# A change to a kernel

A Trainium2 kernel in Tile for eight cores. Each change is traced through the code before it is run; then its result is given, and at the end why.

## The inputs

From the reference program:

~~~python
kernel_name = 'mk_flamingo_gated_d1_seqx_r4_957b65'
~~~

The reference program's inputs, by name, type and shape, before any split over the cores:

~~~text
x: bfloat16 [4, 512, 512]
ctx_2048: bfloat16 [4, 1601, 512]
g_xattn: bfloat16 [1]
g_ffn: bfloat16 [1]
L0_xattn_q_w: bfloat16 [512, 512]
L0_xattn_q_b: bfloat16 [512]
L0_xattn_k_w: bfloat16 [512, 512]
L0_xattn_k_b: bfloat16 [512]
L0_xattn_v_w: bfloat16 [512, 512]
L0_xattn_v_b: bfloat16 [512]
L0_xattn_k_img_w: bfloat16 [512, 512]
L0_xattn_k_img_b: bfloat16 [512]
L0_xattn_v_img_w: bfloat16 [512, 512]
L0_xattn_v_img_b: bfloat16 [512]
L0_xattn_o_w: bfloat16 [512, 512]
L0_xattn_o_b: bfloat16 [512]
L0_xattn_norm_q_w: bfloat16 [512]
L0_xattn_norm_k_w: bfloat16 [512]
L0_xattn_norm_k_img_w: bfloat16 [512]
L0_ffn_w_gate: bfloat16 [512, 8]
L0_ffn_w_gate_up: bfloat16 [8, 512, 512]
L0_ffn_w_down: bfloat16 [8, 256, 512]
L0_ffn_w_sh_gate_up: bfloat16 [512, 2048]
L0_ffn_w_sh_down: bfloat16 [1024, 512]
~~~

## The kernel

This version passes the check below. Parts that the changes do not touch are left out, as marked.

~~~python
import concourse.bass as bass
import concourse.tile as tile
from concourse import mybir
from concourse.libnrt import PhysicalAddress, get_dma_mask_from_physical
from concourse.masks import make_identity
from contextlib import ExitStack
F32 = mybir.dt.float32
BF = mybir.dt.bfloat16
AF = mybir.ActivationFunctionType
OP = mybir.AluOpType
H = 512
NH = 16
HD = 32
IMG = 257
TXTH = 672
QC = 128
NC = 2
E = 8
LIM = 76.0
NBO = 7
def input_shard_spec():
    return {
        "x": (("core_a", "core_b"), "hbm", None),
        "ctx_2048": (("core_a", "core_b"), None, None),
    }
def kernel(tc, ins, outs):
    nc = tc.nc
    out = outs[0]
    with ExitStack() as st:
# ... lines 30 to 53 stand in the diff
        ctx = ins["ctx_2048"][0]
        cn_ = pc.tile([128, 8, H], BF, name="cn", tag="big0")
        cn = cn_[:, 0:NBO, :]
        ident = pc.tile([128, 128], BF, name="ident")
        make_identity(nc, ident[:])
        nc.vector.memset(cn[:, NBO - 1, :], 0.0)
        wnat = {}
        def load_w(name, eng):
            nat = pc.tile([128, 4, 512], BF, name="wnat", tag=f"wgu{7 - len(wnat)}")
            eng.dma_start(out=nat[:], in_=ins[name][:, :].rearrange("(o p) c -> p o c", p=128))
            wnat[name] = nat
        names = ["L0_xattn_norm_k_w", "L0_xattn_k_b", "L0_xattn_norm_q_w", "L0_xattn_norm_k_img_w",
                 "L0_xattn_k_img_b", "L0_xattn_v_b", "L0_xattn_v_img_b"]
        NKW, KB, NQW, NKIW, KIB, VB, VIB = range(7)
        vrow = pc.tile([8, H], BF, name="vrow")
        gt = pc.tile([128, 2], BF, name="gt")
        qb_bc = pc.tile([128, H], BF, name="qb_bc")
        ob_bc = pc.tile([128, H], BF, name="ob_bc")
        xs = pc.tile([128, NC, H], BF, name="xs")
        for i, n in enumerate(names):
            nc.scalar.dma_start(out=vrow[i:i + 1, :], in_=ins[n][:].unsqueeze(0))
        nc.scalar.dma_start(out=qb_bc[:], in_=ins["L0_xattn_q_b"][:].partition_broadcast(128))
        nc.scalar.dma_start(out=xs[:], in_=ins["x"][0].rearrange("(t p) c -> p t c", p=128))
        load_w("L0_xattn_k_w", nc.sync)
        nc.sync.dma_start(out=cn[:, 1:6, :], in_=ctx[bass.ds(par * TXTH + IMG, 640), :].rearrange("(b p) c -> p b c", p=128))
        nc.sync.dma_start(out=cn[0:32, 6, :], in_=ctx[bass.ds(par * TXTH + IMG + 640, 32), :])
        load_w("L0_xattn_q_w", nc.sync)
        nc.sync.dma_start(out=cn[64:65, 6, :], in_=ctx[256:257, :])
        nc.sync.dma_start(out=cn[:, 0, :], in_=ctx[bass.ds(par * 128, 128), :])
        load_w("L0_xattn_v_w", nc.sync)
        load_w("L0_xattn_k_img_w", nc.sync)
        load_w("L0_xattn_v_img_w", nc.sync)
        load_w("L0_xattn_o_w", nc.sync)
        nc.gpsimd.dma_start(out=gt[:, 0:1], in_=ins["g_xattn"][:].partition_broadcast(128))
        nc.gpsimd.dma_start(out=gt[:, 1:2], in_=ins["g_ffn"][:].partition_broadcast(128))
# ... lines 89 to 97 stand in the diff
            for j in range(4):
                nc.gpsimd.memset(hs[j * 32:(j + 1) * 32, oc, oc * 4 + j:oc * 4 + j + 1], 1.0)
        V = pc.tile([128, NBO + 1, NH, 33], BF, name="V")
        nc.gpsimd.memset(V[:, 0:6, :, 32:33], 1.0)
        nc.gpsimd.memset(V[:, 6:8, :, :], 0.0)
        nc.gpsimd.memset(V[0:64, 6, :, 32:33], 1.0)
        nc.gpsimd.memset(V[64:65, 7, :, 32:33], 1.0)
        iota = pc.tile([128, E], F32, name="iota")
        nc.gpsimd.iota(iota[:], [[1, E]], base=0, channel_multiplier=0, allow_small_or_imprecise_dtypes=True)
        kk = pc.tile([128, 8, NH], F32, name="kk")
        nc.vector.memset(kk[:, 6:8, :], 0.0)
        sq_ = pc.tile([128, 4, 896], BF, name="sq", tag="big2")
        sq = sq_[:, :, 0:840]
        nc.vector.memset(sq[:, :, 800:840], 0.0)
        ssk = pc.tile([128, 8], F32, name="ssk")
        nc.vector.memset(ssk[:], 1.0)
        nlk = pc.tile([128, 1], F32, name="nlk")
        nc.vector.memset(nlk[:], 0.0)
        nlq = pc.tile([128, 1], F32, name="nlq")
        nc.vector.memset(nlq[:], 0.0)
        tg = pc.tile([128, NC], F32, name="tg")
        nc.scalar.activation(tg[:], gt[:], AF.Tanh)
        cnt = [0]
        def evict(out_, in_):
            cnt[0] += 1
            if cnt[0] % 2 == 0:
                nc.vector.tensor_copy(out_, in_)
            else:
                nc.scalar.copy(out_, in_)
# ... lines 127 to 140 stand in the diff
        def layernorm(dst, src):
            stats = small.tile([128, 6], F32, name="stats", tag="stats")
            nc.vector.bn_stats(stats[:], src)
            mv = small.tile([128, 2], F32, name="mv", tag="mv")
            nc.vector.bn_aggr(mv[:], stats[:])
            ve = small.tile([128, 1], F32, name="ve", tag="ve")
            nc.vector.tensor_scalar_add(ve[:], mv[:, 1:2], 1e-5)
            rs = small.tile([128, 1], F32, name="rs", tag="rs")
            rsqrt(rs[:], ve[:])
# ... lines 150 to 159 stand in the diff
        qsm = pc.tile([128, 4], F32, name="qsm")
        vbs = pc.tile([128, 4], F32, name="vbs")
        cT = pc.tile([128, 4, 1024], BF, name="cT", tag="big1")
        qss = pc.tile([128, NC, NH], F32, name="qss")
        def ctx_t(b):
            rows = 65 if b == 6 else 128
            t = tp_tile()
            for cc in range(4):
                nc.tensor.transpose(t[:, cc * 128:cc * 128 + rows], cn[0:rows, b, cc * 128:(cc + 1) * 128], ident[0:rows, 0:rows])
            evict(cT[:, :, b * 128:b * 128 + rows], t[:, 0:512].rearrange("p (c k) -> p c k", c=4)[:, :, 0:rows])
        def vectors():
            t = tp_tile()
            for oc in range(4):
# ... lines 173 to 189 stand in the diff
                for cc in range(4):
                    nc.tensor.matmul(kp[:, oc:oc + 1], w[:, cc, oc * 128:(oc + 1) * 128], cT[:, cc, 832:833],
# ... lines 192 to 199 stand in the diff
            for i, b in enumerate(blks):
                c0, rows = {6: (768, 32), 7: (768, 65)}.get(b, (b * 128, 128))
                for oc in range(4):
                    nc.tensor.matmul(ssp[0:rows, i * 16:(i + 1) * 16], sq[:, oc, c0:c0 + rows], hs[:, oc, :],
                                     start=first, stop=i == len(blks) - 1 and oc == 3, skip_group_check=True)
                    first = False
            parts, c0 = [], blks[0]
            n = len(blks) - 1
            parts.append((slice(0, 128), slice(c0, c0 + n), ssp[:, 0:n * 16].rearrange("p (b h) -> p b h", h=NH)))
            lr = slice(0, 32) if blks[-1] == 6 else slice(64, 65)
# ... lines 210 to 220 stand in the diff
            if i == 0:
                nc.vector.reduce_max(nrm[:, 0, :], kk[:].rearrange("p b h -> p h b"), axis=mybir.AxisListType.X)
            t = tp_tile()
            nc.tensor.transpose(t[0:NH, 0:128], nrm[:, i, :], ident[:])
            nc.vector.reduce_max(dst[0:NH, :], t[0:NH, 0:128], axis=mybir.AxisListType.X)
        def x_t(c):
            xn = small.tile([128, H], BF, name="xn", tag="xn")
            layernorm(xn[:], xs[:, c, :])
            t = tp_tile()
            for cc in range(4):
                nc.tensor.transpose(t[:, cc * 128:(cc + 1) * 128], xn[:, cc * 128:(cc + 1) * 128], ident[:])
            xnT = small.tile([128, 4, QC], BF, name="xnT", tag="aT")
            evict(xnT[:], t[:, 0:512].rearrange("p (c k) -> p c k", c=4))
            return xnT
# ... lines 235 to 243 stand in the diff
            nc.vector.tensor_scalar_add(ss[:], ss[:], 512e-6)
            rq = small.tile([128, 1], F32, name="rq", tag="rq")
            rsqrt(rq[:], ss[:])
            qn = small.tile([128, H], BF, name="qn", tag="attn")
            nc.vector.tensor_scalar_mul(qn[:], qf[:], rq[:])
            return qn
        def q_t(c, qn):
# ... lines 251 to 265 stand in the diff
            for oc in range(4):
                nc.tensor.matmul(qs_ps[:, 0:NH], sqq[:, oc, :], hs[:, oc, :], start=oc == 0, stop=oc == 3)
            nc.vector.tensor_copy(qss[:, c, :], qs_ps[:, 0:NH])
        def vproj(b, w):
            vp = pp_tile()
            n = 32 if b == 6 else 128
            for cc in range(4):
                nc.tensor.matmul(vp[0:n, :], cT[:, cc, b * 128:b * 128 + n], w[:, cc, :], start=cc == 0, stop=cc == 3)
            evict(V[0:n, b, :, 0:32], vp[0:n, :].rearrange("p (h d) -> p h d", h=NH))
        def vlone(w):
            vp = pp_tile()
# ... lines 277 to 291 stand in the diff
                self.acc, self.fresh, self.queue = {}, {}, []
            def unit(self, kind, g):
                bank, slot = self.banks(kind, g)
                if bank not in self.acc:
# ... lines 296 to 318 stand in the diff
        att0 = Attention(0, lambda kind, g: divmod(kind * 4 + g, 3), 3)
        with tc.manual_schedule(engines={mybir.EngineType.PE}):
            wkT = transpose_w("L0_xattn_k_w")
# ... lines 322 to 361 stand in the diff
                lambda: qsums(0, qT[0]),
                lambda: qsums(1, qT[1]),
# ... lines 364 to 383 stand in the diff
                pa_ = PhysicalAddress.from_phys(me ^ 1)
# ... lines 385 to 399 stand in the diff
        wg = pc.tile([128, 4, E], BF, name="wg")
        nc.sync.dma_start(out=wg[:], in_=ins["L0_ffn_w_gate"][:, :].rearrange("(c p) e -> p c e", p=128))
        nc.sync.dma_start(out=wsg[:], in_=ins["L0_ffn_w_sh_gate_up"][:, :].rearrange("(c p) f -> p c f", p=128))
        nc.sync.dma_start(out=wsd[:], in_=ins["L0_ffn_w_sh_down"][:, :].rearrange("(c p) f -> p c f", p=128))
        wgu = []
        for e in range(E):
            w = pc.tile([128, 4, 512], BF, name=f"wgu{e}", tag=f"wgu{e}")
            nc.sync.dma_start(out=w[:], in_=ins["L0_ffn_w_gate_up"][e].rearrange("(c p) f -> p c f", p=128))
            nc.sync.dma_start(out=wdn[:, e], in_=ins["L0_ffn_w_down"][e].rearrange("(c p) f -> p c f", p=128))
            wgu.append(w)
        def head_t(attn, aT, g):
            t = tb()
            nc.tensor.transpose(t[:, 0:128], attn[:, g * 128:(g + 1) * 128], ident[:])
# ... lines 413 to 422 stand in the diff
                n = 3 if i < 2 else 2
                rc = small.tile([128, 3, 4, 1], F32, name="rc", tag="rc")
                nc.vector.reciprocal(rc[:, 0:n], att0.acc[i][:, 0:n, :, 32:33])
                nc.vector.tensor_tensor(tmp[:, i * 3:i * 3 + n], att0.acc[i][:, 0:n, :, 0:32], rc[:, 0:n].broadcast_to([128, n, 4, HD]), OP.mult)
            attn = small.tile([128, H], BF, name="attn", tag="attn")
            nc.vector.tensor_add(attn[:].rearrange("p (g h d) -> p g h d", g=4, h=4), tmp[:, 0:4], tmp[:, 4:8])
            aT = small.tile([128, 4, QC], BF, name="aT", tag="aT")
            for g in range(4):
                head_t(attn, aT, g)
            return aT
        def attention1():
            attn = small.tile([128, H], BF, name="attn", tag="attn")
# ... lines 435 to 442 stand in the diff
                head_t(attn, aT, g)
            return aT
        def attention_safe(c):
            aT = small.tile([128, 4, QC], BF, name="aT", tag="aT")
            attn = small.tile([128, H], BF, name="attn", tag="attn")
# ... lines 448 to 459 stand in the diff
                    t = tb()
                    for j in range(4):
                        nc.tensor.transpose(t[:, j * 128:(j + 1) * 128], mr[:, j * 128:(j + 1) * 128], ident[:])
                    mq = small.tile([128, 4], F32, name="mq", tag="ls")
                    nc.vector.reduce_max(mq[:], t[:, 0:512].rearrange("p (j k) -> p j k", j=4), axis=mybir.AxisListType.X)
                    mb = small.tile([128, 4], BF, name="mb", tag="comb")
                    nc.vector.tensor_copy(mb[:], mq[:])
                    bc = sp()
                    for j in range(4):
                        nc.tensor.matmul(bc[:, j * 128:(j + 1) * 128], mb[:, j:j + 1].broadcast_to([128, 128]), ident[:], start=True, stop=True)
# ... lines 470 to 487 stand in the diff
                head_t(attn, aT, g)
            return aT
        def normalise(attn, acc, g):
            rc = small.tile([128, 3, 4, 1], F32, name="rc", tag="rc")
            nc.vector.reciprocal(rc[:, 0:2], acc[:, 0:2, :, 32:33])
            tmp = pc.tile([128, 2, 4, HD], F32, name="tmp", tag="tmp9")
            nc.vector.tensor_tensor(tmp[:], acc[:, 0:2, :, 0:32], rc[:, 0:2].broadcast_to([128, 2, 4, HD]), OP.mult)
            nc.vector.tensor_add(attn[:, g * 128:(g + 1) * 128].rearrange("p (h d) -> p h d", h=4), tmp[:, 0], tmp[:, 1])
        def chain(c, aT):
            o = sp()
            for cc in range(4):
                nc.tensor.matmul(o[:], aT[:, cc, :], woT[:, cc, :], start=cc == 0, stop=cc == 3)
            xb = small.tile([128, H], F32, name="xb", tag="xb")
            nc.vector.scalar_tensor_tensor(xb[:], ob_bc[:], tg[:, 0:1], xs[:, c], OP.mult, OP.add)
            x1 = small.tile([128, H], F32, name="x1", tag="x1")
            nc.vector.scalar_tensor_tensor(x1[:], o[:], tg[:, 0:1], xb[:], OP.mult, OP.add)
            hn = small.tile([128, H], BF, name="hn", tag="xn")
            layernorm(hn[:], x1[:])
            t = tb()
            for cc in range(4):
                nc.tensor.transpose(t[:, cc * 128:(cc + 1) * 128], hn[:, cc * 128:(cc + 1) * 128], ident[:])
            hT = small.tile([128, 4, QC], BF, name="hT", tag="hT")
            nc.vector.tensor_copy(hT[:], t[:, 0:512].rearrange("p (c k) -> p c k", c=4))
            lg = sp()
            for cc in range(4):
                nc.tensor.matmul(lg[:, 0:E], hT[:, cc, :], wg[:, cc, :], start=cc == 0, stop=cc == 3)
            ls = small.tile([128, E], F32, name="ls", tag="ls")
# ... lines 515 to 522 left out
            w12 = small.tile([128, 2], F32, name="w12", tag="w12")
            nc.scalar.activation(w12[:, 0:1], d[:], AF.Tanh, scale=0.5)
            nc.vector.tensor_scalar(w12[:, 1:2], w12[:, 0:1], -0.25, 0.25, OP.mult, OP.add)
            nc.vector.tensor_scalar(w12[:, 0:1], w12[:, 0:1], 0.25, 0.25, OP.mult, OP.add)
            cb = small.tile([128, 2, E], F32, name="cb", tag="cb")
            for i in range(2):
                nc.vector.tensor_scalar(cb[:, i], iota[:], mf[:, i:i + 1], w12[:, i:i + 1], OP.is_equal, OP.mult)
            comb = small.tile([128, E], BF, name="comb", tag="comb")
            nc.vector.tensor_add(comb[:], cb[:, 0], cb[:, 1])
            wb = small.tile([128, E, QC], BF, name="wb", tag="wb")
            for half in range(2):
                wp = sp()
                for e in range(4):
                    nc.tensor.matmul(wp[:, e * 128:(e + 1) * 128], comb[:, half * 4 + e:half * 4 + e + 1].broadcast_to([128, 128]), ident[:],
                                     start=True, stop=True)
                nc.vector.tensor_copy(wb[:, half * 4:half * 4 + 4, :], wp[:].rearrange("p (e k) -> p e k", e=4))
            return x1, hT, wb
        units = [("s", i) for i in range(4)] + [("e", e) for e in range(E)]
# ... lines 541 to 547 stand in the diff
                            lhsT = wgu[i][:, cc, fc * 128:(fc + 1) * 128]
                        else:
                            f0 = (fc // 2) * 1024 + (i * 2 + fc % 2) * 128
                            lhsT = wsg[:, cc, f0:f0 + 128]
                        nc.tensor.matmul(gu[:, fc * QC:(fc + 1) * QC], lhsT, hT[:, cc, :], start=cc == 0, stop=cc == 3, skip_group_check=True)
                th = fpool.tile([128, 2 * QC], F32, name="th", tag="th")
                nc.scalar.activation(th[:], gu[:, 0:2 * QC], AF.Tanh, scale=0.5)
                sg = fpool.tile([128, 2 * QC], F32, name="sg", tag="sg")
                nc.vector.scalar_tensor_tensor(sg[:], th[:], 1.0, gu[:, 0:2 * QC], OP.add, OP.mult)
                act = fpool.tile([128, 2, QC], BF, name="act", tag="act")
                if kd == "e":
                    a0 = fpool.tile([128, 2, QC], BF, name="a0", tag="a0")
                    nc.vector.tensor_mul(a0[:].rearrange("p f q -> p (f q)"), gu[:, 2 * QC:], sg[:])
                    nc.vector.tensor_tensor(act[:], a0[:], wb[:, i:i + 1, :].broadcast_to([128, 2, QC]), OP.mult)
                else:
                    nc.vector.scalar_tensor_tensor(act[:].rearrange("p f q -> p (f q)"), sg[:], 0.5, gu[:, 2 * QC:], OP.mult, OP.mult)
                for fc in range(2):
                    wd = wdn[:, i, fc, :] if kd == "e" else wsd[:, i * 2 + fc, :]
                    nc.tensor.matmul(facc[:], act[:, fc, :], wd, start=ui == 0 and fc == 0, stop=ui == len(units) - 1 and fc == 1)
                yield
            mine = small.tile([128, H], BF, name="mine", tag="mine")
            nc.vector.scalar_tensor_tensor(mine[:], facc[:], tg[:, 1:2], x1[:], OP.mult, OP.add)
            return mine
        ov = out[:, :, :].rearrange("b s h -> (b s) h").rearrange("(r t p) h -> p r t h", r=8, p=128)
        def gather(c, mine, extra=False):
            every = pc.tile([128, 8, H], BF, name=f"every{c}", tag=f"big{c}")
            with tc.collective(replica_groups=groups, shared_outs=[every[:]] + ([nallq[:]] if extra else []), sems=2 if extra else 1) as cc_:
                if extra:
                    cc_.remote_dma_broadcast_einops(nallq[:], nlq[:], remote_sem=cc_.sems[1], repeat="R p f -> S p R f")
                cc_.remote_dma_broadcast_einops(every[:], mine[:], remote_sem=cc_.sems[0], repeat="R p f -> S p R f")
                if extra:
                    cc_.wait_inc(cc_.sems[1], 16, acquire=[nallq[:]])
                cc_.wait_inc(cc_.sems[0], 16, acquire=[every[:]])
            nc.sync.dma_start(out=ov[:, :, c], in_=every[:])
        def run(gen):
            try:
                while True:
                    next(gen)
            except StopIteration as stop:
                return stop.value
        a0 = attention0_rest()
        second = attention1()
        ch0 = chain(0, a0)
        first = ffn(0, *ch0)
        step = 0
        while True:
            try:
                next(second)
            except StopIteration as stop:
# ... lines 597 to 603 stand in the diff
        bnd = pc.tile([128, 2], F32, name="bnd")
        nc.vector.reduce_max(bnd[:, 0:1], nallk[:, :, 0], axis=mybir.AxisListType.X)
        nc.vector.reduce_max(bnd[:, 1:2], nallq[:, :, 0], axis=mybir.AxisListType.X)
        bprod = pc.tile([128, 1], BF, name="bprod")
        nc.vector.tensor_mul(bprod[:], bnd[:, 0:1], bnd[:, 1:2])
        t = tb()
        nc.tensor.transpose(t[0:1, 0:128], bprod[:], ident[:])
        bmax = pc.tile([1, 1], F32, name="bmax")
        nc.vector.reduce_max(bmax[:], t[0:1, 0:128], axis=mybir.AxisListType.X)
        flag = pc.tile([1, 1], mybir.dt.int32, name="flag")
        nc.vector.tensor_scalar(flag[:], bmax[:], LIM * LIM, None, OP.is_gt)
        m1 = run(ffn(1, *ch1))
        gather(1, m1)
        unsafe = nc.values_load(flag[0:1, 0:1], min_val=0, max_val=1)
        with tc.If(unsafe != 0):
            for c in range(NC):
                a = attention_safe(c)
                gather(c, run(ffn(c, *chain(c, a))))
~~~

## The check

Each version is built for the chip and then run in the instruction-level simulator with its race detector on. The run must end, and the outputs must be finite and agree with the reference within bounds. A version can fail by a data race, a semaphore race, a deadlock, NaN or inf, wrong values, a read of memory that it has not written, or a refusal by the build. The simulator fills memory that was never written with NaN and refuses most reads of bytes that still belong to an earlier tile. Tile gives a tile its slot at its first write; tiles of one tag take their slots in the order in which the code first writes them, while other ready work may be reordered; a deadlock over slots is found when the kernel is built.

## Change 1, to the kernel above

~~~diff
--- before.py
+++ after.py
@@ -30,24 +30,33 @@
         pc = st.enter_context(tc.tile_pool(name="const", bufs=1))
         wtp = st.enter_context(tc.tile_pool(name="wtp", bufs=3))
         small = st.enter_context(tc.tile_pool(name="small", bufs=2))
-        ppool = st.enter_context(tc.tile_pool(name="pp", bufs=6))
+        ppool = st.enter_context(tc.tile_pool(name="pp", bufs=4))
         fpool = st.enter_context(tc.tile_pool(name="ff", bufs=2))
-        ps = st.enter_context(tc.tile_pool(name="ps", bufs=4, space=bass.MemoryType.PSUM))
+        ps = st.enter_context(tc.tile_pool(name="ps", bufs=2, space=bass.MemoryType.PSUM))
         pa = st.enter_context(tc.tile_pool(name="pa", bufs=1, space=bass.MemoryType.PSUM))
+        half = []
+        def s_half():
+            if not half:
+                t = ps.tile([128, 2, 512], F32, name="s", tag="s")
+                half.extend([t[:, 1], t[:, 0]])
+            return half.pop()
+        cctr = [0]
         def sp():
-            return ps.tile([128, 512], F32, name="s", tag="s")
+            cctr[0] += 1
+            return pa.tile([128, 512], F32, name="gu", tag=f"acc{1 + cctr[0] % 2}")
         def tb():
-            return ps.tile([128, 1024], BF, name="tb", tag="s")
+            cctr[0] += 1
+            return pa.tile([128, 1024], BF, name="tb", tag=f"acc{1 + cctr[0] % 2}")
         tctr = [0]
-        slots = [(ps, "s"), (pa, "acc0"), (ps, "s"), (pa, "acc1"), (ps, "s"), (pa, "acc2"), (ps, "s"), (pa, "facc")]
+        slots = ["s", "acc0", "s", "acc1", "s", "acc2", "s", "facc"]
+        def pp_tile():
+            tag = slots[tctr[0] % len(slots)]
+            tctr[0] += 1
+            if tag == "s":
+                return s_half()
+            return pa.tile([128, 512], F32, name="pp", tag=tag)[:]
         def tp_tile():
-            pool, tag = slots[tctr[0] % len(slots)]
-            tctr[0] += 1
-            return pool.tile([128, 1024], BF, name="tb", tag=tag)
-        def pp_tile():
-            pool, tag = slots[tctr[0] % len(slots)]
-            tctr[0] += 1
-            return pool.tile([128, 512], F32, name="pp", tag=tag)
+            return pp_tile().bitcast(BF)
         pid = nc.sync.partition_id()
         par = pid % 2
         groups = [list(range(8))]
@@ -89,9 +98,10 @@
         nc.gpsimd.dma_start(out=ob_bc[:], in_=ins["L0_xattn_o_b"][:].partition_broadcast(128))
         negh = pc.tile([128, 16], F32, name="negh")
         nc.vector.memset(negh[:], -0.5)
-        qbd = [pc.tile([128, 4, 4 * QC], BF, name=f"qbd{c}") for c in range(NC)]
-        for c in range(NC):
-            nc.gpsimd.memset(qbd[c][:], 0.0)
+        qbt = [pc.tile([128, 4, 4 * QC], BF, name=f"qbt{c}") for c in range(NC)]
+        qbi = [pc.tile([128, 4, 4 * QC], BF, name=f"qbi{c}") for c in range(NC)]
+        for t_ in qbt + qbi:
+            nc.gpsimd.memset(t_[:], 0.0)
         hs = pc.tile([128, 4, NH], BF, name="hs")
         nc.gpsimd.memset(hs[:], 0.0)
         for oc in range(4):
@@ -127,14 +137,14 @@
         def transpose_w(name):
             nat = wnat[name]
             wT = wtp.tile([128, 4, H], BF, name="wT", tag="wT")
-            for half in range(2):
+            for hf in range(2):
                 t = tp_tile()
-                tv = t[:].rearrange("p (c o k) -> p c o k", c=2, o=4)
+                tv = t.rearrange("p (c o k) -> p c o k", c=2, o=4)
                 for cc in range(2):
                     for oc in range(4):
-                        c0 = (half * 2 + cc) * 128
+                        c0 = (hf * 2 + cc) * 128
                         nc.tensor.transpose(tv[:, cc, oc], nat[:, oc, c0:c0 + 128], ident[:])
-                evict(wT[:, half * 2:half * 2 + 2, :], t[:].rearrange("p (c o) -> p c o", c=2))
+                evict(wT[:, hf * 2:hf * 2 + 2, :], t.rearrange("p (c o) -> p c o", c=2))
             return wT
         def rsqrt(out_, in_, p0=0):
             nc.gpsimd.tensor_tensor(out_, in_, negh[p0:p0 + in_.shape[0], 0:in_.shape[-1]], op=OP.pow)
@@ -150,10 +160,17 @@
             nc.vector.tensor_scalar(dst, src, mv[:, 0:1], rs[:], OP.subtract, OP.mult)
         kT = pc.tile([128, 4, 800], BF, name="kT")
         nc.vector.memset(kk[:, 0:6, :], 0.0)
-        kM = pc.tile([128, 4, 66], BF, name="kM")
-        rk = pc.tile([128, 8], F32, name="rk")
-        rkp = pc.tile([128, 8], F32, name="rkp")
+        kMt = pc.tile([128, 4, 66], BF, name="kMt")
+        kMi = pc.tile([128, 4, 66], BF, name="kMi")
+        nc.gpsimd.memset(kMt[:], 0.0)
+        nc.gpsimd.memset(kMi[:], 0.0)
+        ones = pc.tile([128, 128], BF, name="ones")
+        nc.gpsimd.memset(ones[:], 1.0)
+        half1 = pc.tile([128, 336], F32, name="half1")
+        nc.gpsimd.memset(half1[:], -0.5)
         rk2 = pc.tile([128, 8], F32, name="rk2")
+        qst = pc.tile([128, 4], F32, name="qst")
+        qsi = pc.tile([128, 4], F32, name="qsi")
         nrm = pc.tile([128, 2, NH], BF, name="nrm")
         vcol = pc.tile([128, 4, 8], F32, name="vcol")
         qsc = pc.tile([128, 4], F32, name="qsc")
@@ -173,17 +190,29 @@
                 nc.tensor.transpose(t[:, oc * 8:oc * 8 + 7], vrow[0:7, oc * 128:(oc + 1) * 128], ident[0:7, 0:7])
             nc.vector.tensor_copy(vcol[:, :, 0:7], t[:, 0:32].rearrange("p (o v) -> p o v", v=8)[:, :, 0:7])
             nc.vector.tensor_scalar_mul(qsc[:], vcol[:, :, NQW], float(512.0 / (32.0 ** 0.5)))
+            nc.vector.tensor_mul(qst[:], qsc[:], vcol[:, :, NKW])
+            nc.vector.tensor_mul(qsi[:], qsc[:], vcol[:, :, NKIW])
             nc.vector.tensor_max(qsm[:], vcol[:, :, NKW], vcol[:, :, NKIW])
             nc.vector.scalar_tensor_tensor(qsm[:], vcol[:, :, NKW], -1.0, qsm[:], OP.mult, OP.max)
             nc.vector.scalar_tensor_tensor(qsm[:], vcol[:, :, NKIW], -1.0, qsm[:], OP.mult, OP.max)
+            nc.vector.tensor_mul(qsm[:], qsm[:], qsc[:])
             nc.vector.tensor_add(vbs[:], vcol[:, :, VB], vcol[:, :, VIB])
-        def kproj(w, bi, wi, oc, c0, n):
-            kp = pp_tile()
-            for cc in range(4):
-                nc.tensor.matmul(kp[:, 0:n], w[:, cc, oc * 128:(oc + 1) * 128], cT[:, cc, c0:c0 + n], start=cc == 0, stop=cc == 3)
-            bias = vcol[:, oc, bi:bi + 1]
-            nc.scalar.activation(sq[:, oc, c0:c0 + n], kp[:, 0:n], AF.Square, bias=bias)
-            nc.vector.tensor_scalar(kT[:, oc, c0:c0 + n], kp[:, 0:n], bias, vcol[:, oc, wi:wi + 1], OP.add, OP.mult)
+        def key_scale(c0, n):
+            ss = pp_tile()
+            for oc in range(4):
+                nc.tensor.matmul(ss[:, 0:n], ones[:], sq[:, oc, c0:c0 + n], start=oc == 0, stop=oc == 3)
+            se = small.tile([128, 336], F32, name="se", tag="se")
+            nc.vector.tensor_scalar_add(se[:, 0:n], ss[:, 0:n], 512e-6)
+            rkb = small.tile([128, 336], F32, name="rkb", tag="rkb")
+            nc.gpsimd.tensor_tensor(rkb[:, 0:n], se[:, 0:n], half1[:, 0:n], op=OP.pow)
+            return rkb
+        def kproj(w, bi, oc, c0, n, kp):
+            for cc in range(4):
+                nc.tensor.matmul(kp, w[:, cc, oc * 128:(oc + 1) * 128], cT[:, cc, c0:c0 + n], start=cc == 0, stop=cc == 3, skip_group_check=True)
+            nc.scalar.activation(sq[:, oc, c0:c0 + n], kp, AF.Square, bias=vcol[:, oc, bi:bi + 1])
+        def kstore(bi, kps, rkb, c0, n):
+            for oc in range(4):
+                nc.vector.scalar_tensor_tensor(kT[:, oc, c0:c0 + n], kps[oc], vcol[:, oc, bi:bi + 1], rkb[:, 0:n], OP.add, OP.mult)
         def klone(w):
             kp = pp_tile()
             for oc in range(4):
@@ -192,8 +221,11 @@
                                      start=cc == 0, stop=cc == 3, skip_group_check=True)
             kb = small.tile([128, 4], F32, name="kb", tag="mq")
             nc.vector.tensor_add(kb[:], kp[:, 0:4], vcol[:, :, KIB])
-            nc.vector.tensor_mul(kM[:, :, 64], kb[:], vcol[:, :, NKIW])
             nc.vector.tensor_mul(sq[:, :, 832], kb[:], kb[:])
+            return kb
+        def klone_store(kb):
+            rkb = key_scale(832, 1)
+            nc.vector.tensor_scalar_mul(kMi[:, :, 64], kb[:], rkb[:, 0:1])
         def ksums(blks):
             ssp = pp_tile()
             first = True
@@ -210,11 +242,8 @@
             parts.append((lr, slice(blks[-1], blks[-1] + 1), ssp[lr, n * 16:(n + 1) * 16].rearrange("p (b h) -> p b h", h=NH)))
             for r, cs, src in parts:
                 nc.vector.reduce_sum(ssk[r, cs], src, axis=mybir.AxisListType.X)
-            for r, cs, src in parts:
                 nc.vector.tensor_scalar_add(ssk[r, cs], ssk[r, cs], 512e-6)
-                rsqrt(rk[r, cs], ssk[r, cs], r.start)
-            for r, cs, src in parts:
-                nc.vector.tensor_mul(rk2[r, cs], rk[r, cs], rk[r, cs])
+                nc.vector.reciprocal(rk2[r, cs], ssk[r, cs])
                 w = cs.stop - cs.start
                 nc.vector.tensor_tensor(kk[r, cs, :], src, rk2[r, cs].unsqueeze(2).broadcast_to([r.stop - r.start, w, NH]), OP.mult)
         def norm_max(i, dst):
@@ -235,9 +264,9 @@
         def qproj(c, xnT, wqT):
             q_ps = pp_tile()
             for cc in range(4):
-                nc.tensor.matmul(q_ps[:], xnT[:, cc, :], wqT[:, cc, :], start=cc == 0, stop=cc == 3)
+                nc.tensor.matmul(q_ps, xnT[:, cc, :], wqT[:, cc, :], start=cc == 0, stop=cc == 3)
             qf = small.tile([128, H], F32, name="qf", tag="xb")
-            nc.vector.tensor_add(qf[:], q_ps[:], qb_bc[:])
+            nc.vector.tensor_add(qf[:], q_ps, qb_bc[:])
             ss = small.tile([128, 1], F32, name="ss", tag="ss")
             junk = small.tile([128, H], BF, name="junk", tag="xn")
             nc.scalar.activation(junk[:], qf[:], AF.Square, accum_out=ss[:])
@@ -251,15 +280,17 @@
             t = tp_tile()
             for oc in range(4):
                 nc.tensor.transpose(t[:, oc * 128:(oc + 1) * 128], qn[:, oc * 128:(oc + 1) * 128], ident[:])
-            qT = small.tile([128, 4, QC], BF, name="qT", tag="hT")
-            nc.vector.tensor_tensor(qT[:], t[:, 0:512].rearrange("p (o k) -> p o k", o=4), qsc[:].unsqueeze(2).broadcast_to([128, 4, QC]), OP.mult)
-            for j in range(4):
-                sl = slice(j * 32, (j + 1) * 32)
-                nc.vector.tensor_copy(qbd[c][sl, :, j * QC:(j + 1) * QC], qT[sl])
-            return qT
-        def qsums(c, qT):
-            qw = small.tile([128, 4, QC], F32, name="qw", tag="x1")
-            nc.vector.tensor_tensor(qw[:], qT[:], qsm[:].unsqueeze(2).broadcast_to([128, 4, QC]), OP.mult)
+            tv = t[:, 0:512].rearrange("p (o k) -> p o k", o=4)
+            for qb, w, eng in ((qbt, qst, nc.vector), (qbi, qsi, nc.gpsimd)):
+                qT = small.tile([128, 4, QC], BF, name="qT", tag="hT")
+                nc.vector.tensor_tensor(qT[:], tv, w[:].unsqueeze(2).broadcast_to([128, 4, QC]), OP.mult)
+                for j in range(4):
+                    sl = slice(j * 32, (j + 1) * 32)
+                    eng.tensor_copy(qb[c][sl, :, j * QC:(j + 1) * QC], qT[sl])
+            qw = small.tile([128, 4, QC], BF, name="qw", tag="qw")
+            nc.vector.tensor_tensor(qw[:], tv, qsm[:].unsqueeze(2).broadcast_to([128, 4, QC]), OP.mult)
+            return qw
+        def qsums(c, qw):
             sqq = small.tile([128, 4, QC], BF, name="sqq", tag="wb")
             nc.scalar.activation(sqq[:], qw[:], AF.Square)
             qs_ps = pp_tile()
@@ -277,15 +308,16 @@
             for cc in range(4):
                 nc.tensor.matmul(vp[0:65, :], cT[:, cc, 768:833], w[:, cc, :], start=cc == 0, stop=cc == 3)
             nc.scalar.copy(V[64:65, 7, :, 0:32], vp[64:65, :].rearrange("p (h d) -> p h d", h=NH))
-        for t_ in (rk, rkp):
-            nc.vector.memset(t_[:], 1.0)
         kTp = pc.tile([128, 4, 800], BF, name="kTp")
         Vp = pc.tile([128, NBO, NH, 33], BF, name="Vp")
-        rkm = pc.tile([128, 1], F32, name="rkm")
-        own = {b: (kT, [(V, b, int(b == 0))], rk[:, b:b + 1], 128, b) for b in range(6)}
-        partner = {b: (kTp, [(Vp, b, int(b == 0))], rkp[:, b:b + 1], 128, b) for b in range(6)}
-        mixed = (kM, [(V, 6, 0), (V, 7, 1)], rkm[0:65, :], 65, 0)
+        own = {b: ([(kT, qbt if b else qbi)], [(V, b, int(b == 0))], 128, b) for b in range(6)}
+        partner = {b: ([(kTp, qbt if b else qbi)], [(Vp, b, int(b == 0))], 128, b) for b in range(6)}
+        mixed = ([(kMt, qbt), (kMi, qbi)], [(V, 6, 0), (V, 7, 1)], 65, 0)
         blocks = list(own.values()) + list(partner.values()) + [mixed]
+        def scores(dst, blk, g, c):
+            ks, vl, rows, b = blk
+            for i, (kt, qb) in enumerate(ks):
+                nc.tensor.matmul(dst, kt[:, g, b * 128:b * 128 + rows], qb[c][:, g, :], start=i == 0, stop=i == len(ks) - 1)
         class Attention:
             def __init__(self, c, banks, lag):
                 self.c, self.banks, self.lag = c, banks, lag
@@ -296,23 +328,29 @@
                     self.acc[bank] = pa.tile([128, 3, 4, 33], F32, name="acc", tag=f"acc{bank % 3}")
                     self.fresh[bank] = True
                 return bank, self.acc[bank][:, slot]
-            def step(self, blk, g, last=False):
-                kt, vl, sc, rows, b = blk
-                sc_ps = sp()
-                nc.tensor.matmul(sc_ps[0:rows, :], kt[:, g, b * 128:b * 128 + rows], qbd[self.c][:, g, :], start=True, stop=True)
-                P = ppool.tile([128, 4 * QC], BF, name="P", tag="P")
-                nc.scalar.activation(P[0:rows, :], sc_ps[0:rows, :], AF.Exp, scale=sc)
-                self.queue.append((P, vl, rows, g, last))
+            def step(self, todo, last=False):
+                rows = todo[0][0][2]
+                if len(todo) == 2:
+                    sc_ps = ps.tile([128, 2, 512], F32, name="s", tag="s")
+                else:
+                    sc_ps = s_half().unsqueeze(1)
+                n = len(todo)
+                for i, (blk, g) in enumerate(todo):
+                    scores(sc_ps[0:rows, i], blk, g, self.c)
+                P = ppool.tile([128, 2, 4 * QC], BF, name="P", tag="P")
+                nc.scalar.activation(P[0:rows, 0:n], sc_ps[0:rows, 0:n], AF.Exp)
+                self.queue.append((P, todo, last))
                 if len(self.queue) > self.lag:
                     self.pv()
             def pv(self):
-                P, vl, rows, g, last = self.queue.pop(0)
-                for vt, vb, kind in vl:
-                    bank, acc = self.unit(kind, g)
-                    for j in range(4):
-                        nc.tensor.matmul(acc[:, j, :], P[0:rows, j * QC:(j + 1) * QC], vt[0:rows, vb, g * 4 + j, :],
-                                         start=self.fresh[bank], stop=last, skip_group_check=True)
-                        self.fresh[bank] = False
+                P, todo, last = self.queue.pop(0)
+                for i, ((ks, vl, rows, b), g) in enumerate(todo):
+                    for vt, vb, kind in vl:
+                        bank, acc = self.unit(kind, g)
+                        for j in range(4):
+                            nc.tensor.matmul(acc[:, j, :], P[0:rows, i, j * QC:(j + 1) * QC], vt[0:rows, vb, g * 4 + j, :],
+                                             start=self.fresh[bank], stop=last, skip_group_check=True)
+                            self.fresh[bank] = False
             def flush(self):
                 while self.queue:
                     self.pv()
@@ -322,40 +360,62 @@
             for b in [1, 2, 3, 4, 5, 6]:
                 ctx_t(b)
             vectors()
-            for c0 in (128, 464):
-                for oc in range(4):
-                    kproj(wkT, KB, NKW, oc, c0, 336)
+            kA = [pp_tile()[:, 0:336] for _ in range(4)]
+            for oc in range(4):
+                kproj(wkT, KB, oc, 128, 336, kA[oc])
+            kB = []
+            for oc in range(2):
+                kB.append(pp_tile()[:, 0:336])
+                kproj(wkT, KB, oc, 464, 336, kB[oc])
+            rkb = key_scale(128, 336)
+            kstore(KB, kA, rkb, 128, 336)
+            for oc in range(2, 4):
+                kB.append(pp_tile()[:, 0:336])
+                kproj(wkT, KB, oc, 464, 336, kB[oc])
             wqT = transpose_w("L0_xattn_q_w")
+            rkb = key_scale(464, 336)
+            kstore(KB, kB, rkb, 464, 336)
             xnT = [x_t(0), None]
             qn = [qproj(0, xnT[0], wqT), None]
-            ksums([1, 2, 3, 4, 5, 6])
+            wvT = transpose_w("L0_xattn_v_w")
             xnT[1] = x_t(1)
-            wvT = transpose_w("L0_xattn_v_w")
             ctx_t(0)
+            qT = [None, None]
+            vproj(1, wvT)
+            qT[0] = q_t(0, qn[0])
             qn[1] = qproj(1, xnT[1], wqT)
-            qT = [None, None]
-            qT[0] = q_t(0, qn[0])
-            vproj(1, wvT)
-            slots[:] = [(pa, "facc"), (ps, "s")]
+            vproj(2, wvT)
+            slots[:] = ["facc", "s"]
             hold = {}
             def late_t(key, name):
                 hold[key] = transpose_w(name)
             def late_q(c):
                 qT[c] = q_t(c, qn[c])
+            def late_ki():
+                kp = pp_tile()
+                hold["kp"] = [kp[:, oc * 128:(oc + 1) * 128] for oc in range(4)]
+                for oc in range(4):
+                    kproj(hold["ki"], KIB, oc, 0, 128, hold["kp"][oc])
+            def late_ks():
+                rkb = key_scale(0, 128)
+                kstore(KIB, hold["kp"], rkb, 0, 128)
+            def late_kl():
+                hold["kb"] = klone(hold["ki"])
             fill = [
+                lambda: vproj(3, wvT),
                 lambda: late_t("ki", "L0_xattn_k_img_w"),
-                lambda: vproj(2, wvT),
-                lambda: [kproj(hold["ki"], KIB, NKIW, oc, 0, 128) for oc in (0, 1)],
-                lambda: [kproj(hold["ki"], KIB, NKIW, oc, 0, 128) for oc in (2, 3)],
-                lambda: klone(hold["ki"]),
-                lambda: vproj(3, wvT),
-                lambda: ksums([0, 7]),
                 lambda: vproj(4, wvT),
+                late_ki,
                 lambda: late_t("vi", "L0_xattn_v_img_w"),
+                late_ks,
                 lambda: vproj(5, wvT),
+                late_kl,
                 lambda: vproj(6, wvT),
+                lambda: klone_store(hold["kb"]),
                 lambda: vproj(0, hold["vi"]),
                 lambda: vlone(hold["vi"]),
+                lambda: ksums([1, 2, 3, 4, 5, 6]),
+                lambda: ksums([0, 7]),
                 lambda: norm_max(0, nlk),
                 lambda: late_q(1),
                 lambda: late_t("o", "L0_xattn_o_w"),
@@ -364,20 +424,19 @@
             ]
             for b in (1, 2, 3, 4, 5, 0):
                 for g in range(4):
-                    att0.step(own[b], g)
+                    att0.step([(own[b], g)])
                     if fill:
                         fill.pop(0)()
             nc.vector.tensor_max(nrm[:, 1, :], qss[:, 0, :], qss[:, 1, :])
             norm_max(1, nlq)
             woT = hold["o"]
-        nc.vector.tensor_copy(kM[:, :, 0:32], kT[:, :, 768:800])
+        nc.vector.tensor_copy(kMt[:, :, 0:32], kT[:, :, 768:800])
         nallk = pc.tile([128, 8, 1], F32, name="nallk")
         nallq = pc.tile([128, 8, 1], F32, name="nallq")
-        with tc.collective(replica_groups=groups, shared_outs=[kTp[:], Vp[:], rkp[:], nallk[:]], sems=4) as cc_:
+        with tc.collective(replica_groups=groups, shared_outs=[kTp[:], Vp[:], nallk[:]], sems=3) as cc_:
             pairs = [
                 (0, kTp[:].rearrange("p b k -> p (b k)"), kT[:].rearrange("p b k -> p (b k)")),
-                (1, rkp[:], rk[:]),
-                (2, Vp[:].rearrange("p b h d -> p (b h d)"), V[:, 0:NBO].rearrange("p b h d -> p (b h d)")),
+                (1, Vp[:].rearrange("p b h d -> p (b h d)"), V[:, 0:NBO].rearrange("p b h d -> p (b h d)")),
             ]
             for arm in tc.SwitchCoreId([mybir.EngineType.Pool], n=128):
                 me = int(arm) % 128
@@ -385,15 +444,12 @@
                 mask = get_dma_mask_from_physical(me, me ^ 1)
                 for i, dst, src in pairs:
                     cc_.remote_dma(dst, src, remote_sem=cc_.sems[i], pid=pa_.pnc, routing_id=pa_.rid, dma_engine_mask=mask)
-            cc_.remote_dma_broadcast_einops(nallk[:], nlk[:], remote_sem=cc_.sems[3], repeat="R p f -> S p R f")
-            cc_.wait_inc(cc_.sems[3], 16, acquire=[nallk[:]])
-            for (i, dst, src), tl in zip(pairs, (kTp, rkp, Vp)):
+            cc_.remote_dma_broadcast_einops(nallk[:], nlk[:], remote_sem=cc_.sems[2], repeat="R p f -> S p R f")
+            cc_.wait_inc(cc_.sems[2], 16, acquire=[nallk[:]])
+            for (i, dst, src), tl in zip(pairs, (kTp, Vp)):
                 cc_.wait_inc(cc_.sems[i], 16, acquire=[tl[:]])
-        nc.vector.tensor_copy(kM[:, :, 32:64], kTp[:, :, 768:800])
+        nc.vector.tensor_copy(kMt[:, :, 32:64], kTp[:, :, 768:800])
         nc.vector.tensor_copy(V[32:64, 6, :, :], Vp[0:32, 6, :, :])
-        nc.vector.tensor_copy(rkm[0:32, :], rk[0:32, 6:7])
-        nc.vector.tensor_copy(rkm[32:64, :], rkp[0:32, 6:7])
-        nc.vector.tensor_copy(rkm[64:65, :], rk[64:65, 7:8])
         wdn = pc.tile([128, E, 2, 512], BF, name="wdn")
         wsg = pc.tile([128, 4, 2048], BF, name="wsg")
         wsd = pc.tile([128, 8, 512], BF, name="wsd")
@@ -413,10 +469,10 @@
             nc.vector.tensor_scalar_add(aT[:, g, :], t[:, 0:128], vbs[:, g:g + 1])
         def attention0_rest():
             for b in (1, 2, 3, 4, 5, 0):
-                for g in range(4):
-                    att0.step(partner[b], g)
-            for g in range(4):
-                att0.step(mixed, g, last=True)
+                for g in (0, 2):
+                    att0.step([(partner[b], g), (partner[b], g + 1)])
+            for g in (0, 2):
+                att0.step([(mixed, g), (mixed, g + 1)], last=True)
             att0.flush()
             tmp = pc.tile([128, 9, 4, HD], F32, name="tmp9", tag="tmp9")
             for i in range(3):
@@ -435,8 +491,8 @@
             aT = small.tile([128, 4, QC], BF, name="aT", tag="aT")
             att = Attention(1, lambda kind, g: (3 * g, kind), 2)
             for g in range(4):
-                for i, blk in enumerate(blocks):
-                    att.step(blk, g, last=i == len(blocks) - 1)
+                for i in range(0, len(blocks), 2):
+                    att.step([(blk, g) for blk in blocks[i:i + 2]], last=i == len(blocks) - 1)
                     yield
                 att.flush()
                 normalise(attn, att.acc[3 * g], g)
@@ -448,12 +504,13 @@
             for g in range(4):
                 m = pc.tile([128, 2, 512], F32, name="m", tag="big2")
                 nc.vector.memset(m[:], -3.0e38)
-                for bi, (kt, vl, sc, rows, b) in enumerate(blocks):
-                    s = sp()
-                    nc.tensor.matmul(s[0:rows, :], kt[:, g, b * 128:b * 128 + rows], qbd[c][:, g, :], start=True, stop=True)
+                for blk in blocks:
+                    vl, rows = blk[1], blk[2]
+                    s = s_half()
+                    scores(s[0:rows, :], blk, g, c)
                     parts = [(slice(0, 64), 0), (slice(64, 65), 1)] if len(vl) == 2 else [(slice(0, 128), vl[0][2])]
                     for sl, kind in parts:
-                        nc.vector.scalar_tensor_tensor(m[sl, kind, :], s[sl, :], sc[sl], m[sl, kind, :], OP.mult, OP.max)
+                        nc.vector.tensor_tensor(m[sl, kind, :], s[sl, :], m[sl, kind, :], OP.max)
                 for kind in range(2):
                     mr = ppool.tile([128, 512], BF, name="mr", tag="P")
                     nc.vector.tensor_copy(mr[:], m[:, kind, :])
@@ -470,18 +527,19 @@
                     nc.vector.tensor_copy(m[:, kind, :], bc[:])
                 acc = pa.tile([128, 3, 4, 33], F32, name="acc", tag="acc0")
                 first = True
-                for bi, (kt, vl, sc, rows, b) in enumerate(blocks):
-                    s = sp()
-                    nc.tensor.matmul(s[0:rows, :], kt[:, g, b * 128:b * 128 + rows], qbd[c][:, g, :], start=True, stop=True)
-                    P = ppool.tile([128, 4 * QC], BF, name="P", tag="P")
+                for bi, blk in enumerate(blocks):
+                    vl, rows = blk[1], blk[2]
+                    s = s_half()
+                    scores(s[0:rows, :], blk, g, c)
+                    P = ppool.tile([128, 2, 4 * QC], BF, name="P", tag="P")
                     sh = small.tile([128, 512], F32, name="sh", tag="xb")
                     parts = [(slice(0, 64), 0), (slice(64, 65), 1)] if len(vl) == 2 else [(slice(0, 128), vl[0][2])]
                     for sl, kind in parts:
-                        nc.vector.scalar_tensor_tensor(sh[sl, :], s[sl, :], sc[sl], m[sl, kind, :], OP.mult, OP.subtract)
-                    nc.scalar.activation(P[0:rows, :], sh[0:rows, :], AF.Exp)
+                        nc.vector.tensor_tensor(sh[sl, :], s[sl, :], m[sl, kind, :], OP.subtract)
+                    nc.scalar.activation(P[0:rows, 0], sh[0:rows, :], AF.Exp)
                     for j in range(4):
                         for vt, vb, kind in vl:
-                            nc.tensor.matmul(acc[:, kind, j, :], P[0:rows, j * QC:(j + 1) * QC], vt[0:rows, vb, g * 4 + j, :],
+                            nc.tensor.matmul(acc[:, kind, j, :], P[0:rows, 0, j * QC:(j + 1) * QC], vt[0:rows, vb, g * 4 + j, :],
                                              start=first, stop=bi == len(blocks) - 1, skip_group_check=True)
                             first = False
                 normalise(attn, acc, g)
@@ -541,7 +599,7 @@
         def ffn(c, x1, hT, wb):
             facc = pa.tile([128, 512], F32, name="facc", tag="facc")
             for ui, (kd, i) in enumerate(units):
-                gu = pa.tile([128, 512], F32, name="gu", tag=f"acc{1 + ui % 2}")
+                gu = sp()
                 for fc in range(4):
                     for cc in range(4):
                         if kd == "e":
@@ -597,7 +655,7 @@
                 a1 = stop.value
                 break
             step += 1
-            if step % 6 == 0:
+            if step % 3 == 0:
                 next(first)
         ch1 = chain(1, a1)
         gather(0, run(first), extra=True)
~~~

### Trace

1. The hunks in order.
- Pools: `ppool` bufs 6→4. `ps` bufs 4→2, with tiles now `[128, 2, 512]` F32 handed out in halves by `s_half()`. `sp()`/`tb()` move to `acc1`/`acc2`. `pp_tile` follows the `slots` list, and `tp_tile` bitcasts it.
- `qbd` becomes `qbt`/`qbi`. `transpose_w` gets a loop-name change.
- `kMt`, `kMi`, `ones`, `half1`, `qst`, `qsi` are added; `rk`, `rkp` go.
- `vectors` gains weight products. `kproj` splits into `key_scale`, `kproj`, `kstore`; `klone` also splits.
- `ksums` uses `reciprocal`. `qproj` has a small edit. `q_t`/`qsums` use the tag `qw`.
- The block tuples and `scores` change; `Attention.step`/`pv` take pairs.
- The prologue order and fill list change. The exchange goes from four semaphores to three, without `rkp`.
- `attention0_rest` and `attention1` take pairs; `attention_safe` takes single blocks through `s_half()`. `gu = sp()`; interleave every 3 steps.

2. PSUM size. One `s` tile is 2*512*4 = 4096 bytes per partition, which is two 2 KiB banks. Two of them take four banks; `acc0`, `acc1`, `acc2`, `facc` take the other four. The total is 8 of 8. Each half is exactly one bank, so no matmul output crosses a bank. Closed.

3. Does a half free its bank alone? `t = ps.tile([128, 2, 512], F32, name="s", tag="s")` makes one tile, and both list entries are views of it. A release belongs to a tile and depends on all of its accessors. A pair therefore keeps its slot until the last reader of either half, and the tag has two slots.

4. Which slot does each prologue call take? `tctr` starts at 0. The list is `["s", "acc0", "s", "acc1", "s", "acc2", "s", "facc"]`, so even indices are `s`. Pairs are named T0, T1, ...; each serves two even indices, with the a half popped first.
- `transpose_w("L0_xattn_k_w")`, two calls: 0 T0a, 1 acc0.
- `ctx_t` for six blocks: 2 T0b, 3 acc1, 4 T1a, 5 acc2, 6 T1b, 7 facc.
- `vectors`: 8 T2a.
- `kA`, four calls: 9 acc0, 10 T2b, 11 acc1, 12 T3a.
- `kB` for oc 0 and 1: 13 acc2, 14 T3b.
- `key_scale(128, 336)`: 15 facc.
- `kB` for oc 2 and 3: 16 T4a, 17 acc0.
- `transpose_w("L0_xattn_q_w")`: 18 T4b, 19 acc1.
- `key_scale(464, 336)`: 20 T5a.

5. Can the first group proceed? T2 takes T0's slot after the evictions. T3 takes T1's slot likewise. Indices 9 to 15 hold acc0, T2, acc1, T3, acc2, facc, all distinct. `kstore(KB, kA, rkb, 128, 336)` reads acc0, T2b, acc1 and T3a, so T2 is then free and T4 gets its slot. Closed for this group.

6. Can T5 get a slot? Its first write is the matmul `ss[:, 0:n], ones[:], sq[:, oc, c0:c0 + n]` of the second `key_scale`. At that point T3 still owes the read of `kB[1]` (T3b), and T4 owes the read of `kB[2]` (T4a). Both reads are in `kstore(KB, kB, rkb, 464, 336)`. That call takes `rkb[:, 0:n]`, which comes from `se`, which comes from T5's `ss`. So T5 waits for T3 or T4 to be released, and both wait for T5. T4b's transpose eviction does not help, because T4a keeps the pair.

7. Could reordering break the cycle? The dependency `ss` → `se` → `rkb` → `kstore` is data, and T3 and T4 come before T5 in the order of first writes. Moving other work changes neither slot owner. Could an unseen call shift the parity? Lines 322 to 361 stand in the diff, and so does the whole of `vectors` after its `tp_tile()`. The only left-out lines, 515 to 522, are in `chain`, which runs later. The cycle holds.

8. The fill phase, briefly. Indices 21 to 30 serve `x_t`, `qproj`, two for `transpose_w`, `x_t`, `ctx_t`, `vproj`, `q_t`, `qproj`, `vproj`, so `tctr` is 31 at `slots[:] = ["facc", "s"]`. Then `vproj(3)` takes `s`, `late_t("ki")` takes `facc` and `s`, `vproj(4)` takes `facc`, and `late_ki` takes `s`. The held projection is not in `facc`, so the two transposes of `vi` can reuse `facc`. No earlier fault lies here.

9. SBUF space, in bytes per partition with 32-byte padding.
- `const`: `big0`, `big1`, `big2` 23552; `wgu` 32768; `qbt`/`qbi` 16384; `wdn`, `wsg`, `wsd` 40960; `kT`, `kTp`, `V`, `Vp` 28640; `tmp9` 4608; the rest about 9700. This is about 156600.
- `wtp` 12288, `ppool` 8192, `fpool` 6144.
- `small`, two buffers of about 15580: 31160, with lines 515 to 522 estimated.

The total is about 214400. The Trainium skill's SBUF page puts the usable size at approximately 208 KiB (212992) after a 16 KiB scratch. This is a narrow excess against an approximate limit, with some tiles unseen. A space refusal is possible but not established.

10. Operand rules. `gpsimd.tensor_tensor(rkb..., se..., half1...)` reads SBUF only, and the `gpsimd.tensor_copy` into `qbi` reads the SBUF tile `qT`, so the PSUM ban on GpSimd is kept. `kstore` has one PSUM tensor input (`kps[oc]`) beside SBUF `rkb`, within the PSUM page's limit of one for VectorE. Closed.

11. New reads. `kMt` and `kMi` are zeroed whole, so `scores` over 65 rows reads written bytes. `ones` is memset before use. The unwritten columns of P are not read by `pv`, which uses the same rows and indices. Closed.

12. Exchange. Semaphores 0, 1, 2 serve `kTp`, `Vp`, `nallk`, each with its own wait of 16; the removed `rkp` transfer takes its wait and its `rkm` copies with it. Closed.

13. Weighing. The slot cycle in step 6 is independent of schedule and lies in the first part of the PE program: the second `key_scale` needs a third `s` pair while both slots are kept by key projections that only its own result can release. The space excess in step 9 would be a different build refusal, but rests on an approximate limit. The forecast is a deadlock over PSUM slots, found at the build.

Verdict before the run: it deadlocks (chance of passing: 4 in 100).

### Result

The version was refused by the build.

~~~text
ValueError: Not enough space for pool "ff" with 6 kb per partition, max_allocated=0 in MemoryType.SB. There was 4.5 kb per partition left
Pool allocated at kernel.py:40
~~~

## Trying a fix

Step 9 names this space excess: pool "ff" wants 6 kb, 4.5 kb is left, so 1.5 kb must go. Tags `se` and `rkb` cost 2688 bytes each; writing the power in place removes one. Step 6 names a second build fault; storing `kB` before the query transpose mends it.

~~~diff
--- before.py
+++ after.py
@@ -204,7 +204,6 @@
             se = small.tile([128, 336], F32, name="se", tag="se")
             nc.vector.tensor_scalar_add(se[:, 0:n], ss[:, 0:n], 512e-6)
-            rkb = small.tile([128, 336], F32, name="rkb", tag="rkb")
-            nc.gpsimd.tensor_tensor(rkb[:, 0:n], se[:, 0:n], half1[:, 0:n], op=OP.pow)
-            return rkb
+            nc.gpsimd.tensor_tensor(se[:, 0:n], se[:, 0:n], half1[:, 0:n], op=OP.pow)
+            return se
         def kproj(w, bi, oc, c0, n, kp):
             for cc in range(4):
@@ -373,7 +372,7 @@
                 kB.append(pp_tile()[:, 0:336])
                 kproj(wkT, KB, oc, 464, 336, kB[oc])
-            wqT = transpose_w("L0_xattn_q_w")
             rkb = key_scale(464, 336)
             kstore(KB, kB, rkb, 464, 336)
+            wqT = transpose_w("L0_xattn_q_w")
             xnT = [x_t(0), None]
             qn = [qproj(0, xnT[0], wqT), None]
~~~

The freed 2688 bytes raise the room for "ff" from 4.5 to about 7.1 kb, above 6. The second `key_scale` now takes index 18, T4b, in a pair already open, so `kstore` can release T3 and T4 before T5 is needed; later indices and parity stay. The new risk is the in-place power, which reads and writes the same elements. Another hidden build or value fault remains possible, but the later slot order closes on paper. Chance of passing: 77 in 100.

The patched version passed the check.

The pass confirms that the space now suffices and that the printed order builds and gives right values; the patched version was not run on a chip. The in-place power cures the space refusal. No run tested the move of `key_scale(464, 336)` and `kstore` alone, so the slot deadlock rests on recounting. Given up are the separate `rkb` tile and the second key scale's place behind the query transpose.

## Why change 1 failed

Each SBUF pool takes, for every tag, its largest tile times the buffers, and all pools open together must fit in what a partition has; the message reports that `ff` no longer did. Before the change the pools were about 19776 bytes smaller, which kept "ff" within the space. By the code, a pair in `ps` is freed only when both halves have been read, so a tile needed to produce a value must not wait for a pair whose reader takes that value; before the change no key projection was held for a later tile, since each `kproj` read its own tile out at once.

On a chip. The build refuses this version, so no program exists and nothing reaches a chip.

The trace in hindsight. Step 13 went wrong in its ranking. Step 9 had reached the real cause: its total of about 214400 against about 212800 is an excess of about 1600 bytes, close to what the message gives. It then set this aside as "possible but not established" because the limit was "approximate" and some tiles were unseen. The skill's figure, 224 KiB less the 16 KiB scratch, is about 208 KiB, and the message agrees with the total to about 0.1 kb. The 6144 bytes of `ff` were already counted, so the total supported the refusal before the run.

The slot cycle of step 6 was not run, since the space refusal came first; recounted from the printed code, it stands. In the patched version the second `key_scale` takes index 18, the free half beside `kB[2]`, and its `kstore` comes before index 20 opens the next pair.

Step 8 counted only `tctr` and left out the halves that `att0.step` takes; recounting them shows no cycle there. Its two tiles for `vi` take `facc` and a half of an `s` pair, not `facc` twice.

To carry over. When a change enlarges or adds SBUF tiles, or gives a pool more tags or buffers, add up all SBUF pools open together in bytes against 224 KiB less 16 KiB, and rank an excess of even 1.5 KiB as a refusal by the build that can precede any fault over slots.
